# PSUM bank reassignment for the query/key projection and the expert ranks, with the ranks moved one step later and the K constant rows filled inside the pipeline

A Trainium2 kernel in raw Bass, reviewed for correctness before it was run.

## The reference

~~~python
import numpy as np
import jax
import jax.numpy as jnp
def _softmax(x, axis=-1):
    return jax.nn.softmax(x, axis=axis)
def _gelu(x):
    return jax.nn.gelu(x, approximate=True)
def _silu(x):
    return jax.nn.silu(x)
def _sigmoid(x):
    return jax.nn.sigmoid(x)
def _layernorm(x, axis=-1, eps=1e-05):
    m = jnp.mean(x, axis=axis, keepdims=True)
    v = jnp.var(x, axis=axis, keepdims=True)
    return (x - m) / jnp.sqrt(v + eps)
def _scatter_add(tgt, idx, src, axis=0):
    return tgt.at[idx].add(src)
def _segment_sum(src, seg, n):
    return jax.ops.segment_sum(src, seg, n)
kernel_name = 'mk_audio_tower_d1_tok_audfeat512_r4_d1231c'
def setup_inputs(seed: int=0):
    np.random.seed(seed)
    _w = jnp.asarray
    def _rec_inputs():
        import jax
        import jax.numpy as jnp
        _rk = jax.random.key(seed)
        x = -0.000125008 + 0.999885 * jax.random.normal(jax.random.fold_in(_rk, 1), (32, 256, 128), jnp.float32)
        return x
    x = _rec_inputs()
    def _L0_tok_setup():
        import jax, jax.numpy as jnp
        import numpy as np
        OFFSETS = np.array([-2, -1, 0, 1, 2], dtype=np.int32)
        STRIDE = 1
        def _valid_window_indices(T):
            t = np.arange(0, T, STRIDE, dtype=np.int32)
            idx = t[:, None] + OFFSETS[None, :]
            valid = np.all((idx >= 0) & (idx < T), axis=1)
            return jnp.asarray(idx[valid])
        key = jax.random.key(seed)
        kx, kw = jax.random.split(key)
        B, T, F, K, U = (32, 512, 128, len(OFFSETS), 128)
        x = jax.random.normal(kx, (B, T, F), dtype=jnp.float32)
        W = jax.random.normal(kw, (K * F, U), dtype=jnp.float32) * (1.0 / np.sqrt(K * F))
        b = jnp.zeros((U,), dtype=jnp.float32)
        return {'x': x, 'W': W, 'b': b}
    _L0_tok_all = _L0_tok_setup()
    _L0_tok_in = {k: v for k, v in _L0_tok_all.items() if k in ('W', 'b')}
    del _L0_tok_all
    def _L0_attn_setup():
        import jax, jax.numpy as jnp
        import numpy as np
        EPS = 1e-05
        key = jax.random.key(seed)
        ks = jax.random.split(key, 5)
        B, T, D = (2, 1024, 128)
        x = jax.random.normal(ks[0], (B, T, D), dtype=jnp.float32)
        w_qkv = jax.random.normal(ks[1], (D, 3 * D), dtype=jnp.float32) * (1.0 / np.sqrt(D))
        w_out = jax.random.normal(ks[2], (D, D), dtype=jnp.float32) * (1.0 / np.sqrt(D))
        b_out = jnp.zeros((D,), dtype=jnp.float32)
        gamma = jnp.ones((D,), dtype=jnp.float32)
        beta = jnp.zeros((D,), dtype=jnp.float32)
        return {'x': x, 'w_qkv': w_qkv, 'w_out': w_out, 'b_out': b_out, 'gamma': gamma, 'beta': beta}
    _L0_attn_all = _L0_attn_setup()
    _L0_attn_in = {k: v for k, v in _L0_attn_all.items() if k in ('w_qkv', 'w_out', 'b_out', 'gamma', 'beta')}
    del _L0_attn_all
    def _L0_ffn_setup():
        import jax, jax.numpy as jnp
        import numpy as np
        B, S, H, E, F = (4, 512, 128, 8, 128)
        key = jax.random.key(seed)
        k = jax.random.split(key, 7)
        x = jax.random.normal(k[0], (B, S, H), dtype=jnp.float32)
        Wr = jax.random.normal(k[1], (H, E), dtype=jnp.float32) / np.sqrt(H)
        br = jnp.zeros((E,), dtype=jnp.float32)
        W1 = jax.random.normal(k[2], (E, H, F), dtype=jnp.float32) / np.sqrt(H)
        b1 = jnp.zeros((E, F), dtype=jnp.float32)
        W2 = jax.random.normal(k[3], (E, F, H), dtype=jnp.float32) / np.sqrt(F)
        b2 = jnp.zeros((E, H), dtype=jnp.float32)
        return {'x': x, 'Wr': Wr, 'br': br, 'W1': W1, 'b1': b1, 'W2': W2, 'b2': b2}
    _L0_ffn_all = _L0_ffn_setup()
    _L0_ffn_in = {k: v for k, v in _L0_ffn_all.items() if k in ('Wr', 'br', 'W1', 'b1', 'W2', 'b2')}
    del _L0_ffn_all
    return {'x': x, 'L0_tok_W': _L0_tok_in['W'], 'L0_tok_b': _L0_tok_in['b'], 'L0_attn_w_qkv': _L0_attn_in['w_qkv'], 'L0_attn_w_out': _L0_attn_in['w_out'], 'L0_attn_b_out': _L0_attn_in['b_out'], 'L0_attn_gamma': _L0_attn_in['gamma'], 'L0_attn_beta': _L0_attn_in['beta'], 'L0_ffn_Wr': _L0_ffn_in['Wr'], 'L0_ffn_br': _L0_ffn_in['br'], 'L0_ffn_W1': _L0_ffn_in['W1'], 'L0_ffn_b1': _L0_ffn_in['b1'], 'L0_ffn_W2': _L0_ffn_in['W2'], 'L0_ffn_b2': _L0_ffn_in['b2']}
def reference(x, L0_tok_W, L0_tok_b, L0_attn_w_qkv, L0_attn_w_out, L0_attn_b_out, L0_attn_gamma, L0_attn_beta, L0_ffn_Wr, L0_ffn_br, L0_ffn_W1, L0_ffn_b1, L0_ffn_W2, L0_ffn_b2):
    import jax
    import jax.numpy as jnp
    def _L0_tok_ref(x, W, b):
        import jax, jax.numpy as jnp
        import numpy as np
        OFFSETS = np.array([-2, -1, 0, 1, 2], dtype=np.int32)
        STRIDE = 1
        def _valid_window_indices(T):
            t = np.arange(0, T, STRIDE, dtype=np.int32)
            idx = t[:, None] + OFFSETS[None, :]
            valid = np.all((idx >= 0) & (idx < T), axis=1)
            return jnp.asarray(idx[valid])
        B, T, F = x.shape
        idx = _valid_window_indices(T)
        win = x[:, idx, :]
        Tp, K = idx.shape
        win = win.reshape(B, Tp, K * F)
        return jnp.einsum('btd,du->btu', win, W) + b
    def _L0_attn_ref(x, w_qkv, w_out, b_out, gamma, beta):
        import jax, jax.numpy as jnp
        import numpy as np
        EPS = 1e-05
        B, T, D = x.shape
        H = 8
        hd = D // H
        scale = 1.0 / jnp.sqrt(jnp.asarray(hd, x.dtype))
        residual = x
        mu = jnp.mean(x, axis=-1, keepdims=True)
        var = jnp.mean((x - mu) ** 2, axis=-1, keepdims=True)
        xn = (x - mu) / jnp.sqrt(var + EPS) * gamma + beta
        qkv = (xn @ w_qkv).reshape(B, T, 3, H, hd)
        q, k, v = (qkv[:, :, 0], qkv[:, :, 1], qkv[:, :, 2])
        attn = jnp.einsum('bthd,bshd->bhts', q, k) * scale
        causal = jnp.triu(jnp.ones((T, T), dtype=bool), k=1)
        attn = jnp.where(causal[None, None], -jnp.inf, attn)
        attn = jax.nn.softmax(attn, axis=-1)
        out = jnp.einsum('bhts,bshd->bthd', attn, v).reshape(B, T, D)
        out = out @ w_out + b_out
        return out + residual
    def _L0_ffn_ref(x, Wr, br, W1, b1, W2, b2):
        import jax, jax.numpy as jnp
        import numpy as np
        B, S, H, E, F = (4, 512, 128, 8, 128)
        b, s, h = x.shape
        xt = x.reshape(-1, h)
        logits = xt @ Wr + br
        probs = jax.nn.softmax(logits, axis=-1)
        G = jnp.max(probs, axis=-1)
        idx = jnp.argmax(probs, axis=-1)
        h1 = jax.nn.relu(jnp.einsum('nh,ehf->nef', xt, W1) + b1)
        eo = jnp.einsum('nef,efh->neh', h1, W2) + b2
        Eout = jnp.take_along_axis(eo, idx[:, None, None], axis=1)[:, 0, :]
        y = G[:, None] * Eout
        return y.reshape(b, s, h)
    h = _L0_tok_ref(x, L0_tok_W, L0_tok_b)
    h = h + _L0_attn_ref(_layernorm(h, axis=-1), L0_attn_w_qkv, L0_attn_w_out, L0_attn_b_out, L0_attn_gamma, L0_attn_beta)
    h = h + _L0_ffn_ref(_layernorm(h, axis=-1), L0_ffn_Wr, L0_ffn_br, L0_ffn_W1, L0_ffn_b1, L0_ffn_W2, L0_ffn_b2)
    return h
_drawn_inputs = setup_inputs
def setup_inputs(seed=0):
    import zlib
    import numpy as np
    out = dict(_drawn_inputs(seed))
    spreads = {'L0_tok_b': (0.0, 0.1),
     'L0_attn_b_out': (0.0, 0.1),
     'L0_attn_gamma': (1.0, 0.2),
     'L0_attn_beta': (0.0, 0.1),
     'L0_ffn_br': (0.0, 0.1),
     'L0_ffn_b1': (0.0, 0.569),
     'L0_ffn_b2': (0.0, 0.415)}
    factors = {}
    for name, (base, spread) in spreads.items():
        noise = np.random.default_rng([zlib.crc32(name.encode()), seed]).standard_normal(out[name].shape)
        drawn = base * np.exp(spread * noise) if base else spread * noise
        out[name] = jnp.asarray(drawn.astype(out[name].dtype))
    for name, factor in factors.items():
        out[name] = (out[name] * factor).astype(out[name].dtype)
    return out
~~~

## The kernel before

This version passed the check below.

Parts that the change does not touch are left out, as marked.

~~~python
from contextlib import ExitStack
import concourse.bass as bass
from concourse import mybir
F32 = mybir.dt.float32
BF16 = mybir.dt.bfloat16
I32 = mybir.dt.int32
ALU = mybir.AluOpType
ACT = mybir.ActivationFunctionType
AX = mybir.AxisListType
EPS = 1e-5
HEADS = 8
NEG = -1e30
UNROLL = 4
def build(nc, x, tok_w, tok_b, w_qkv, w_out, b_out, gamma, beta, w_r, b_r, w_1, b_1, w_2, b_2, out):
    NB, TIN, D = x.shape
    TAPS = tok_w.shape[0] // D
    T = TIN - TAPS + 1
    HALF = T // 2
    HD = D // HEADS
    E = w_r.shape[1]
    TOKENS = NB * T
    TRI = 3 * HALF
    REC = 2 * D + 2
    GATE, IDCOL = 2 * D, 2 * D + 1
    BIN = 64 * 128
    TILES = TOKENS // 128 + E - 1
    PAD_TILE = E * BIN // 128
    NO_TOKEN = 1 << 20
    PARTS = 3
    ROWS = 6 * HD
    STACKS = [(0, 0, 1, 1), (1, 0, 3, 0), (0, 2 * HD, 1, 1), (1, 2 * HD, 4, 0), (0, 4 * HD, 0, 2), (1, 4 * HD, 3, 2)]
    MROWS = ROWS + PARTS
    LAST = 7
    assert TOKENS % 128 == 0 and T % 2 == 0 and TOKENS + 128 <= BIN and D == 128 and E == 8
    bins = nc.dram_tensor("bins", [E * BIN + 128, REC], F32, kind="Internal").ap()
    splits = nc.dram_tensor("splits", [2, 2 * PARTS, 128, T], BF16, kind="Internal").ap()
    with ExitStack() as ctx:
        def sb(name, shape, dt=F32):
            return ctx.enter_context(nc.sbuf_tensor(name, shape, dt))
        def sem(name):
            return ctx.enter_context(nc.semaphore(name))
# ... lines 42 to 51 left out
        W_COLS = 3 * D + 1
# ... lines 53 to 95 left out
        Q = sb("Q", [128, 4, HEADS, T], BF16)
        K = sb("K", [128, 4, HEADS, T], BF16)
        V = sb("V", [128, 4, 2, HEADS, 32])
# ... lines 99 to 103 left out
        P = sb("P", [128, HEADS, TRI])
# ... lines 105 to 127 left out
        RING, Y_RING, GROUP = 16, 8, 4
# ... lines 129 to 151 left out
        ps = ctx.enter_context(nc.psum_tensor("ps", [128, 8, 512], F32))
# ... lines 153 to 205 left out
        def wait_apart(eng):
            eng.sem_inc(passed_waits, 1)
        def wait(eng, s, b, per=1, upto=None, rows=NB):
            upto = per if upto is None else upto
            if isinstance(b.k, int):
                n, upto = (b.n, upto) if b.n < rows else (rows - 1, per)
                if per * n + upto > 0:
                    eng.wait_ge(s, per * n + upto)
            else:
                eng.wait_ge(s, b.k * (per * b.unroll) + (per * b.r + upto))
                if eng is nc.sync:
                    wait_apart(eng)
# ... lines 218 to 267 left out
        def _(sp):
# ... lines 269 to 291 left out
            def step(i):
# ... lines 293 to 304 left out
                if b.live():
                    wait(sp, nmT_sb, b)
                    wait(sp, trn_ps, b.lag(4), per=HEADS)
                    sp.dma_start(Q[ROWS:MROWS, b.r % 4], nmaxT[:, b.r % 2, :]).then_inc(max_in[b.r % 2], 16)
                b = i.lag(1)
                if b.live():
                    d, c = b.r % 2, b.r % 4
                    wait(sp, trn_ps, b.lag(4), per=HEADS)
                    for n, (operand, first_row, where, other) in enumerate(STACKS):
                        if n == 0:
# ... lines 315 to 343 left out
        def _(pool):
# ... lines 345 to 374 left out
            def keep_causal(b, hd):
                wait(pool, exp_sb, b, per=HEADS, upto=hd + 1)
                wait_apart(pool)
                v = P[0:HALF, hd, :]
# ... lines 379 to 381 left out
            def norm_factors(b):
                c = b.r % 2
                wait(pool, mv_sb, b)
                wait(pool, z_sb, b.lag(2), per=2)
                wait(pool, base_part, b.lag(1), per=2)
                wait_apart(pool)
                g.tensor_scalar(var_e[0:HALF, 0:2], mv[0:HALF, c, :, 1], 1.0, EPS, ALU.mult, ALU.add)
                g.tensor_scalar(neg_m[0:HALF], mv[0:HALF, c, :, 0], -1.0, 0.0, ALU.mult, ALU.add)
                g.tensor_scalar(var_e[0:HALF, 2:4], mv[0:HALF, c, :, 1], 1.0 + EPS, EPS * EPS, ALU.mult,
                                ALU.add).then_inc(pool_var, 1)
                wait(pool, pool_var, b)
                g.tensor_tensor(rstd[0:HALF, c, :], var_e[0:HALF], neg_half[0:HALF], ALU.pow).then_inc(pool_rstd, 1)
                wait(pool, pool_rstd, b)
                g.tensor_tensor(neg_mr[0:HALF], neg_m[0:HALF], rstd[0:HALF, c, 0:2], ALU.mult)
                g.tensor_scalar(one_r[0:HALF], rstd[0:HALF, c, 0:2], 1.0, 1.0, ALU.mult, ALU.add).then_inc(pool_sc, 1)
            def add_bias(b):
                wait(pool, base_part, b, per=2)
                if isinstance(b.k, int) and b.n == 0:
                    pool.wait_ge(s_setup, 1)
                g.tensor_tensor(base[0:HALF, b.ap, :, :].rearrange("p a c u -> p (a c u)"),
                                base_h[0:HALF].rearrange("p c u -> p (c u)"),
                                o_bias[0:HALF].rearrange("p c u -> p (c u)"), ALU.add).then_inc(base_sb, 1)
            def norm_factor2(b):
                c = b.r % 2
                wait(pool, mv2_sb, b)
                wait(pool, z3_sb, b.lag(2), per=2)
                wait_apart(pool)
                g.tensor_scalar(neg_m2[0:HALF], mv2[0:HALF, c, :, 0], -1.0, 0.0, ALU.mult, ALU.add)
                g.tensor_scalar(var2_e[0:HALF], mv2[0:HALF, c, :, 1], 1.0, EPS, ALU.mult, ALU.add).then_inc(pool_var2, 1)
                wait(pool, pool_var2, b)
                g.tensor_tensor(rstd2[0:HALF, c, :], var2_e[0:HALF], neg_half[0:HALF, 0:2], ALU.pow).then_inc(pool_rstd2, 1)
                wait(pool, pool_rstd2, b)
                g.tensor_tensor(neg_mz2[0:HALF, c], neg_m2[0:HALF], rstd2[0:HALF, c], ALU.mult).then_inc(rstd2_sb, 1)
            def scatter(b, n):
                c = b.r % 4
                if n == 0:
                    wait(pool, slot_sb, b)
                    wait(pool, gate_sb, b)
                    wait(pool, id_sb, b)
                    wait(pool, z3_sb, b, per=2)
                    wait_apart(pool)
                g.indirect_dma_start(bins, bass.IndirectOffsetOnAxis(ap=slot[0:HALF, c, n:n + 1], axis=0),
                                     rec[0:HALF, c, n, :], None, bounds_check=E * BIN - 1,
                                     oob_is_err=False).then_inc(scattered[b.r % 4], 16)
            def step(i):
                b, r, q = i.lag(4), i.lag(6), i.lag(7)
# ... lines 428 to 441 left out
            def step_b(t):
# ... lines 443 to 445 left out
                g.indirect_dma_start(out.rearrange("b t u -> (b t) u"),
                                     bass.IndirectOffsetOnAxis(ap=tile_in[:, t.r % RING, IDCOL:REC].bitcast(I32), axis=0),
                                     y[:, c, :], None, bounds_check=TOKENS - 1,
                                     oob_is_err=False).then_inc(y_out[c], 16)
            pipeline_b(pool, step_b, upto=3, lag=3)
        @block.scalar
        def _(act):
            a = nc.scalar
            def exp_scores(b, hd):
                wait(act, trn_ps, b, per=HEADS, upto=hd + 1)
                wait(act, av_ps, b.lag(1), per=HEADS, upto=hd + 1)
                a.activation(P[0:HALF, hd, :], ps[0:HALF, TRN + hd % 2, 0:TRI], ACT.Exp).then_inc(exp_sb, 1)
            def xT_copy(b):
                wait(act, xT_ps, b)
                wait(act, conv_ps, b.lag(2))
                a.copy(xT[:, b.r % 2, :], ps[:, M0, 0:TIN]).then_inc(xT_sb, 1)
            def zT_copy(b):
                wait(act, zT_ps, b)
                wait(act, v_ps, b.lag(2))
                a.copy(zT[:, b.r % 2, :], ps[:, M1, 0:T]).then_inc(zT_sb, 1)
            def qk_copy(b):
                c = b.r % 2
                if isinstance(b.k, int) and b.n == 0:
                    act.wait_ge(s_setup, 1)
                wait(act, qk_ps, b)
                wait(act, rest1, b.lag(2))
                for n in range(2):
                    a.activation(qk[:, c, n, :], ps[:, M1, n * T:(n + 1) * T], ACT.Identity,
                                 bias=qk_bias[:, n:n + 1]).then_inc(qk_sb, 1)
                wait(act, qk_sb, b, per=2)
                wait_dma(act, split_out, b.lag(2), dmas=2)
                a.copy(split(c, 0), qk[:, c]).then_inc(part1, 1)
            def second_parts(b):
                wait(act, rest1, b)
                a.copy(split(b.r % 2, 1), rest[:, b.r % 2]).then_inc(part2, 1)
            def v_copy(b):
                wait(act, v_ps, b)
                wait(act, av_ps, b.lag(4), per=HEADS)
                a.copy(V[0:HALF, b.r % 4, :, :, 0:HD].rearrange("p c h d -> p (c h) d"),
                       ps[0:HALF, M0, 0:2 * D].rearrange("p (c d) -> p c d", d=HD)).then_inc(v_sb, 1)
            def nmaxT_copy(b):
                wait(act, nmT_ps, b)
                wait_dma(act, max_in, b.lag(2))
                a.copy(nmaxT[:, b.r % 2, :], ps[0:PARTS * HEADS, MID, 0:T // 2 + 0].bitcast(BF16)[:, 0:T]).then_inc(nmT_sb, 1)
            def oT_copy(b):
                wait(act, av_ps, b, per=HEADS)
                wait(act, o_ps, b.lag(1))
                a.copy(oT[:], ps[:, AV, 0:2 * T].rearrange("p (c t) -> p c t", c=2)).then_inc(oT_sb, 1)
            def cT_copy(b):
                wait(act, cT_ps, b)
                wait(act, proj_ps, b.lag(2))
                a.copy(cT[:, b.r % 2, :], ps[:, M0, 0:T]).then_inc(cT_sb, 1)
            def z3T_copy(b):
                wait(act, z3T_ps, b)
                wait(act, lg_ps, b.lag(2))
                a.copy(z3T[:, b.r % 2, :], ps[:, M0, 0:T]).then_inc(z3T_sb, 1)
            def residual(b):
                c = b.r % 2
# ... lines 504 to 557 left out
                    wait(act, tT_ps, t, rows=TILES)
                    wait(act, hid_ps, t.lag(2), rows=TILES)
                    a.copy(tT[:, t.r % 2, :], ps[:, 0 + t.r % 2, 0:128]).then_inc(tT_sb, 1)
                b = t.lag(1)
                if b.live(TILES):
                    wait(act, hid_ps, b, rows=TILES)
                    wait(act, y_ps, b.lag(2), rows=TILES)
                    a.activation(hidT[:, b.r % 2, :], ps[:, 2 + b.r % 2, 0:128], ACT.Relu,
                                 bias=expert[:, b.r % 4, 3 * D:W_COLS]).then_inc(hid_sb, 1)
            pipeline_b(act, step_b, upto=1)
        @block.vector
        def _(dve):
            v = nc.vector
            v.memset(ones_row[:], 1.0).then_inc(s_fill, 1)
            v.memset(V[:], 0.0).then_inc(s_fill, 1)
            v.memset(K[ROWS:MROWS], 1.0).then_inc(s_fill, 1)
            v.memset(w_r_sb[:, E:D], 0.0).then_inc(s_fill, 1)
            v.memset(blank[:, 0:IDCOL], 0.0).then_inc(s_fill, 1)
            v.memset(blank[:, IDCOL:REC].bitcast(I32), NO_TOKEN).then_inc(s_fill, 1)
            dve.wait_ge(s_fill, 6)
            v.memset(V[:, :, :, :, HD:HD + 1], 1.0).then_inc(s_fill, 1)
            dve.wait_ge(loads, 16 * 7)
            for n in range(2):
                v.tensor_copy(w_raw[:, n, :].rearrange("p (d h) -> p d h", h=HEADS),
                              w_qkv_sb[:, n * D:(n + 1) * D].rearrange("p (h d) -> p d h", h=HEADS)).then_inc(s_setup_pe, 1)
            scale = float(HD) ** -0.5
            v.tensor_scalar(gamma_q[:], gamma_sb[:], scale, None, ALU.mult).then_inc(s_setup_pe, 1)
            dve.wait_ge(s_setup_pe, 3)
            v.tensor_scalar(w_q[:], w_raw[:, 0, :], gamma_q[:, 0:1], None, ALU.mult)
            v.tensor_scalar(w_k[:], w_raw[:, 1, :], gamma_sb[:, 0:1], None, ALU.mult)
            v.tensor_scalar(w_v[:], w_qkv_sb[:, 2 * D:3 * D], gamma_sb[:, 0:1], None, ALU.mult)
            dve.wait_ge(tokeniser_in, 32)
            def fold_biases():
                dve.wait_ge(s_ptail, 1)
                v.tensor_scalar(qk_bias[:, 0:1], ps[:, 4, 0:1], scale, None, ALU.mult)
                v.tensor_copy(qk_bias[:, 1:2], ps[:, 4, 1:2])
                v.tensor_copy(v_bias[:], ps[:, 4, 2:3]).then_inc(s_setup_pe, 1)
                dve.wait_ge(s_ptail, 2)
                v.tensor_tensor(o_bias_row[:], ps[0:1, 5, 0:D], b_out_sb[:], ALU.add).then_inc(s_setup_pe, 1)
                dve.wait_ge(s_ptail, 3)
                v.tensor_copy(o_bias[:, 0, :], ps[:, 4, 0:D])
                v.tensor_copy(o_bias[:, 1, :], ps[:, 4, 0:D]).then_inc(s_setup, 1)
                dve.wait_ge(s_const, 1)
            def row_max(b, hd):
                wait(dve, nat_ps, b, per=HEADS, upto=hd + 1)
                v.tensor_reduce(nmax3[0:HALF, b.r % 2, hd, :],
                                ps[0:HALF, NAT + hd % 2, 0:TRI].rearrange("p (c s) -> p c s", c=3),
                                AX.X, ALU.max, negate=True).then_inc(max_sb, 1)
            def negate_max(b):
                c = b.r % 2
                wait(dve, max_sb, b, per=HEADS)
                v.tensor_copy(nmax[0:HALF, 0, :], nmax3[0:HALF, c, :, 0])
                v.tensor_tensor(nmax[0:HALF, 1, :], nmax3[0:HALF, c, :, 1], nmax3[0:HALF, c, :, 2], ALU.min).then_inc(nm_sb, 1)
# ... lines 611 to 620 left out
            def max_part2(b):
                wait(dve, nmp2, b)
                v.tensor_tensor(nmax_parts[0:HALF, b.r % 2, :, 2, :], nmax_rest[0:HALF], nmax_parts[0:HALF, b.r % 2, :, 1, :],
                                ALU.subtract).then_inc(nmp3, 1)
            def third_parts(b):
                wait(dve, part2, b)
                wait_dma(dve, third_out, b.lag(2))
                v.tensor_tensor(split(b.r % 2, 2), rest[:, b.r % 2], split(b.r % 2, 1),
                                ALU.subtract).then_inc(part3, 1)
            def first_rest(b):
                c = b.r % 2
                wait(dve, part1, b)
                wait(dve, part3, b.lag(2))
                v.tensor_tensor(rest[:, c], qk[:, c], split(c, 0), ALU.subtract).then_inc(rest1, 1)
            def tokens(b):
                wait(dve, conv_ps, b)
                wait(dve, base_part, b.lag(2), per=2)
                v.tensor_tensor(h[0:HALF, b.r % 2], ps[0:HALF, M1, 0:2 * D].rearrange("p (c u) -> p c u", c=2),
                                tok_b_sb[0:HALF, None, :].to_broadcast([HALF, 2, D]), ALU.add).then_inc(h_sb, 1)
            def token_stats(b):
                wait(dve, h_sb, b)
                for n in range(2):
                    v.bn_stats(stats[0:HALF, n, :], h[0:HALF, b.r % 2, n, :]).then_inc(st1, 1)
            def token_moments(b):
                c = b.r % 2
                wait(dve, st1, b, per=2)
                wait_apart(dve)
                v.bn_aggr(mv[0:HALF, c, 0, :], stats[0:HALF, 0, :])
# ... lines 649 to 660 left out
            def divide(b):
# ... lines 662 to 664 left out
                v.tensor_tensor(cn[0:HALF, b.r % 2].rearrange("p c (h d) -> p (c h) d", d=HD), o[:, :, 0:HD],
                                rsum[0:HALF, :, None].to_broadcast([HALF, 16, HD]), ALU.mult).then_inc(cn_sb, 1)
            def residual(b):
                wait(dve, proj_ps, b)
                wait(dve, base_sb, b)
                wait_dma(dve, scattered, b.lag(4), dmas=2)
                v.tensor_tensor(rec[0:HALF, b.r % 4, :, D:2 * D], ps[0:HALF, M0, 0:2 * D].rearrange("p (c u) -> p c u", c=2),
                                base[0:HALF, b.ap, :, :].rearrange("p a c u -> p (a c) u"), ALU.add).then_inc(h2_sb, 1)
            def residual_stats(b):
                wait(dve, h2_sb, b)
                for n in range(2):
                    v.bn_stats(stats2[0:HALF, n, :], rec[0:HALF, b.r % 4, n, D:2 * D]).then_inc(st2, 1)
            def residual_moments(b):
                c = b.r % 2
                wait(dve, st2, b, per=2)
                wait_apart(dve)
                v.bn_aggr(mv2[0:HALF, c, 0, :], stats2[0:HALF, 0, :])
                v.bn_aggr(mv2[0:HALF, c, 1, :], stats2[0:HALF, 1, :]).then_inc(mv2_sb, 1)
            def logit_bias(b):
                wait(dve, lg_ps, b)
                v.tensor_tensor(lg[0:HALF], ps[0:HALF, M1, 0:2 * D].rearrange("p (c u) -> p c u", c=2)[:, :, 0:E],
                                b_r_sb[0:HALF, None, :].to_broadcast([HALF, 2, E]), ALU.add).then_inc(lg_sb, 1)
            def logit_max(b):
                wait(dve, lg_sb, b)
# ... lines 689 to 704 left out
                wait(dve, rank_ps, b.lag(2))
                v.tensor_tensor(onehot[0:HALF, b.r % 2], hit[0:HALF], first[0:HALF, :, None].to_broadcast([HALF, 2, E]),
                                ALU.is_equal).then_inc(onehot_sb, 1)
            def record_id(b):
                v.tensor_copy(rec[0:HALF, b.r % 4, :, IDCOL].bitcast(I32), token[0:HALF]).then_inc(id_sb, 1)
                v.tensor_scalar(token[0:HALF], token[0:HALF], float(T), None, ALU.add).then_inc(token_moved, 1)
            def exp_sum(b):
                wait(dve, lexp_sb, b)
                v.tensor_reduce(lsum[0:HALF], lexp[0:HALF, b.r % 2], AX.X, ALU.add).then_inc(lsum_sb, 1)
            def record_gate(b):
                wait(dve, lsum_sb, b)
                v.reciprocal(rec[0:HALF, b.r % 4, :, GATE], lsum[0:HALF]).then_inc(gate_sb, 1)
            def positions(b):
                wait(dve, rank_ps, b)
                wait(dve, slots_moved, b.lag(1))
                v.tensor_tensor(pos[0:HALF], ps[0:HALF, MID, 0:2 * E].rearrange("p (c e) -> p c e", e=E),
                                next_slot[0:HALF, None, :].to_broadcast([HALF, 2, E]), ALU.add).then_inc(pos_sb, 1)
            def own_position(b):
                wait(dve, pos_sb, b)
                v.tensor_tensor(next_slot[0:HALF], ps[0:HALF, MID, 2 * E:3 * E], next_slot[0:HALF], ALU.add).then_inc(slots_moved, 1)
                v.tensor_tensor(pos_own[0:HALF], pos[0:HALF], onehot[0:HALF, b.r % 2], ALU.mult).then_inc(own_sb, 1)
            def slot_sum(b):
                wait(dve, own_sb, b)
                v.tensor_reduce(slot_f[0:HALF], pos_own[0:HALF], AX.X, ALU.add).then_inc(slotf_sb, 1)
            def slot_number(b):
                wait(dve, slotf_sb, b)
                v.tensor_copy(slot[0:HALF, b.r % 4, :], slot_f[0:HALF]).then_inc(slot_sb, 1)
            def step(i):
                j, n, u, r, q = i.lag(1), i.lag(2), i.lag(5), i.lag(6), i.lag(7)
                def turn(*work):
                    for stage, b, *rest_of in work:
                        if b.live():
                            stage(b, *rest_of)
                turn((positions, q), (own_position, q), (row_max, n, 0), (slot_sum, q), (third_parts, j))
                turn((row_max, n, 1), (slot_number, q))
                turn((tokens, i), (row_max, n, 2), (token_stats, i), (token_moments, i))
                if isinstance(i.k, int) and i.n == 0:
                    fold_biases()
                turn((row_max, n, 3))
                turn((prob_sums, u), (divide, u), (row_max, n, 4), (logit_bias, r), (normalise, i, 0), (logit_max, r),
                     (normalise, i, 1), (logit_diff, r))
                turn((row_max, n, 5), (hits, r), (record_id, r))
                turn((first_hit, r), (row_max, n, 6), (one_expert, r), (exp_sum, r))
                turn((residual, u), (row_max, n, 7), (residual_stats, u), (negate_max, n), (residual_moments, u), (max_part0, n),
                     (record_gate, r), (max_rest, n), (first_rest, i), (max_part1, n))
                turn((max_part2, n))
            pipeline(dve, step)
            chain = [0]
            def link(ins):
                chain[0] += 1
                ins.then_inc(s_plan2, 1)
                dve.wait_ge(s_plan2, chain[0])
            dve.wait_ge(slots_moved, NB)
            v.tensor_copy(tail_i[:], next_slot[0:1]).then_inc(s_tail, 1)
            link(v.tensor_tensor(count_i[:], next_slot[0:1], bin_start[0:1], ALU.subtract))
            link(v.tensor_scalar(tiles_i[:], count_i[:], 7, None, ALU.logical_shift_right))
            link(v.tensor_copy(tiles_f[:], tiles_i[:]))
            link(v.tensor_tensor_scan(tiles_end[:], one_e[:], tiles_f[:], 0.0, ALU.mult, ALU.add))
            v.tensor_scalar(skip[:], tiles_f[:], -1.0, float(BIN // 128), ALU.mult, ALU.add)
            link(v.tensor_tensor(passed[:], tiles_end[:, None, :].to_broadcast([1, TILES, E]),
                                 tile_no[:, :, None].to_broadcast([1, TILES, E]), ALU.is_le))
            link(v.tensor_tensor(skipped[:], passed[:], skip[:, None, :].to_broadcast([1, TILES, E]), ALU.mult))
            link(v.tensor_reduce(start_f[:], skipped[:], AX.X, ALU.add))
            link(v.tensor_tensor(row_f[:], tile_no[:], start_f[:], ALU.add))
            v.tensor_scalar(row_i[:], row_f[:], float(PAD_TILE), None, ALU.min).then_inc(s_plan, 1)
# ... lines 770 to 775 left out
            def step_b(t, e=None):
# ... lines 777 to 780 left out
                if b.live(TILES):
                    wait(dve, y_ps, b, rows=TILES)
                    wait(dve, y_sb, b.lag(2), rows=TILES)
                    v.tensor_tensor(y_part[:, b.r % 2, :], ps[:, 6 + b.r % 2, 0:D],
                                    expert[:, b.r % 4, 2 * D:3 * D], ALU.add).then_inc(y_half, 1)
                b = t.lag(4)
                if b.live(TILES):
# ... lines 788 to 791 left out
                    v.scalar_tensor_tensor(y[:, b.r % Y_RING, :], y_part[:, b.r % 2, :], tile_in[:, b.r % RING, GATE:GATE + 1],
                                           tile_in[:, b.r % RING, D:2 * D], ALU.mult, ALU.add).then_inc(y_sb, 1)
            pipeline_b(dve, step_b, upto=4, table=expert_i, max_val=E - 1)
        @block.tensor
        def _(pe):
            mm, tp = nc.tensor.matmul, nc.tensor.transpose
            def fold_biases():
                pe.wait_ge(loads, 16 * 7)
                pe.wait_ge(s_setup_pe, 3)
                pe.wait_ge(s_const, 1)
                mm(ps[:, 4, 0:1], w_raw[:, 0, :], beta_sb[:], start=True, stop=True)
                mm(ps[:, 4, 1:2], w_raw[:, 1, :], beta_sb[:], start=True, stop=True)
                mm(ps[:, 4, 2:3], w_qkv_sb[:, 2 * D:3 * D], beta_sb[:], start=True, stop=True).then_inc(s_ptail, 1)
                pe.wait_ge(s_setup_pe, 4)
                mm(ps[0:1, 5, 0:D], v_bias[:], w_out_sb[:], start=True, stop=True).then_inc(s_ptail, 1)
                pe.wait_ge(s_setup_pe, 5)
                mm(ps[:, 4, 0:D], ones_row[:], o_bias_row[:], start=True, stop=True).then_inc(s_ptail, 1)
                pe.wait_ge(s_setup, 1)
            def x_transpose(b):
                wait_dma(pe, x_in, b)
                wait(pe, v_sb, b.lag(2))
                wait(pe, z3T_sb, b.lag(7))
                for n in range(2):
                    last = tp(ps[:, M0, n * 128:(n + 1) * 128], xt[:, b.r % 4, n, :], ident[:])
                last.then_inc(xT_ps, 1)
            def conv(b, n):
                if n == 0:
                    wait(pe, xT_sb, b)
                    wait(pe, qk_sb, b.lag(1), per=2)
                for k in range(TAPS):
                    last = mm(ps[0:HALF, M1, n * D:(n + 1) * D], xT[:, b.r % 2, n * HALF + k:(n + 1) * HALF + k],
                              tok_w_sb[:, k, :], start=(k == 0), stop=(k == TAPS - 1))
                if n == 1:
                    last.then_inc(conv_ps, 1)
            def z_transpose(b):
                wait(pe, z_sb, b, per=2)
                wait(pe, lg_sb, b.lag(6))
                for n in range(2):
                    last = tp(ps[:, M1, n * HALF:(n + 1) * HALF], z[0:HALF, b.r % 2, n, :], ident[0:HALF, 0:HALF])
                last.then_inc(zT_ps, 1)
            def project_qk(b):
                wait(pe, zT_sb, b)
                for n, w in enumerate((w_q, w_k)):
                    last = mm(ps[:, M1, n * T:(n + 1) * T], w[:], zT[:, b.r % 2, :], start=True, stop=True)
                last.then_inc(qk_ps, 1)
            def project_v(b):
                wait(pe, h2_sb, b.lag(5))
                wait(pe, xT_sb, b.lag(-1))
                for n in range(2):
                    last = mm(ps[0:HALF, M0, n * D:(n + 1) * D], zT[:, b.r % 2, n * HALF:(n + 1) * HALF], w_v[:],
                              start=True, stop=True)
                last.then_inc(v_ps, 1)
            def scores(b, hd):
                if hd == 0:
                    wait_dma(pe, stack_in, b, dmas=len(STACKS))
                c, bank = b.r % 4, NAT + hd % 2
                wait(pe, max_sb, b, per=HEADS, upto=hd - 1)
                mm(ps[0:HALF, bank, 0:HALF], Q[0:ROWS, c, hd, 0:HALF], K[0:ROWS, c, hd, 0:HALF], start=True, stop=False,
                   skip_group_check=True)
                mm(ps[0:HALF, bank, HALF:TRI], Q[0:ROWS, c, hd, HALF:T], K[0:ROWS, c, hd, :], start=False, stop=False,
                   skip_group_check=True)
                mm(bass_diag(ps[0:HALF, bank, 0:TRI]), ident_bf[0:HALF, 0:HALF], causal[0:HALF], start=False, stop=True,
                   skip_group_check=True).then_inc(nat_ps, 1)
            def scores_T(b, hd):
                if hd == 0:
                    wait_dma(pe, max_in, b)
                c, bank = b.r % 4, TRN + hd % 2
                wait(pe, exp_sb, b, per=HEADS, upto=hd - 1)
                mm(ps[0:HALF, bank, 0:T], K[0:MROWS, c, hd, 0:HALF], Q[0:MROWS, c, hd, :], start=True, stop=True,
                   skip_group_check=True)
                mm(ps[0:HALF, bank, T:TRI], K[0:MROWS, c, hd, HALF:T], Q[0:MROWS, c, hd, HALF:T], start=False, stop=True,
                   skip_group_check=True).then_inc(trn_ps, 1)
            def values(b, hd):
                if hd == 0:
                    wait(pe, oT_sb, b.lag(1))
                    wait(pe, v_sb, b)
                wait(pe, sel_sb, b, per=HEADS, upto=hd + 1)
                c, s, j = b.r % 4, hd // 4, 32 * (hd % 4)
                mm(ps[j:j + 32, AV, s * T:(s + 1) * T], V[0:HALF, c, 0, hd, :], P[0:HALF, hd, 0:T], start=True, stop=False,
                   skip_group_check=True)
                mm(ps[j:j + 32, AV, s * T + HALF:(s + 1) * T], V[0:HALF, c, 1, hd, :], P[0:HALF, hd, T:TRI],
                   start=False, stop=True, skip_group_check=True).then_inc(av_ps, 1)
            def max_transpose(b):
                wait(pe, nmp3, b)
                wait(pe, slots_moved, b.lag(4))
                wait(pe, cn_sb, b.lag(3))
                wait(pe, nmT_sb, b.lag(1))
                for n in range(2):
                    last = tp(ps[0:PARTS * HEADS, MID, n * HALF // 2:(n + 1) * HALF // 2].bitcast(BF16),
                              nmax_parts[0:HALF, b.r % 2, n].rearrange("p s h -> p (s h)"), ident_bf[0:HALF, 0:HALF])
                last.then_inc(nmT_ps, 1)
            def heads_transpose(b):
                wait(pe, oT_sb, b)
                wait(pe, nmT_sb, b.lag(-2))
                wait(pe, slots_moved, b.lag(2))
                for n in range(2):
                    for s in range(2):
                        last = tp(ps[0:HALF, MID, (2 * n + s) * 128:(2 * n + s + 1) * 128],
                                  oT[:, s, n * HALF:(n + 1) * HALF], ident[:])
                last.then_inc(o_ps, 1)
            def c_transpose(b):
                wait(pe, cn_sb, b)
                wait(pe, xT_sb, b.lag(-6))
                wait(pe, z3T_sb, b.lag(1))
                for n in range(2):
                    last = tp(ps[:, M0, n * HALF:(n + 1) * HALF], cn[0:HALF, b.r % 2, n, :], ident[0:HALF, 0:HALF])
                last.then_inc(cT_ps, 1)
            def project_out(b):
                wait(pe, cT_sb, b)
                for n in range(2):
                    last = mm(ps[0:HALF, M0, n * D:(n + 1) * D], cT[:, b.r % 2, n * HALF:(n + 1) * HALF], w_out_sb[:],
                              start=True, stop=True)
                last.then_inc(proj_ps, 1)
            def z3_transpose(b):
                wait(pe, z3_sb, b, per=2)
                wait(pe, v_sb, b.lag(-5))
                wait(pe, h2_sb, b)
                for n in range(2):
                    last = tp(ps[:, M0, n * HALF:(n + 1) * HALF], rec[0:HALF, b.r % 4, n, 0:D], ident[0:HALF, 0:HALF])
                last.then_inc(z3T_ps, 1)
            def logits(b):
                wait(pe, z3T_sb, b)
                wait(pe, h_sb, b.lag(-6))
                for n in range(2):
                    last = mm(ps[0:HALF, M1, n * D:(n + 1) * D], z3T[:, b.r % 2, n * HALF:(n + 1) * HALF], w_r_sb[:],
                              start=True, stop=True)
                last.then_inc(lg_ps, 1)
            def ranks(b):
                wait(pe, onehot_sb, b)
                wait(pe, cn_sb, b.lag(-1))
                wait(pe, slots_moved, b.lag(1))
                oh = onehot[0:HALF, b.r % 2]
                mm(ps[0:HALF, MID, 0:2 * E], before[0:HALF], oh.rearrange("p c e -> p (c e)"), start=True, stop=False,
                   skip_group_check=True)
                mm(ps[0:HALF, MID, E:2 * E], ones_bf[0:HALF], oh[:, 0, :], start=False, stop=True, skip_group_check=True)
                for n in range(2):
                    last = mm(ps[0:HALF, MID, 2 * E:3 * E], ones_bf[0:HALF], oh[:, n, :], start=False, stop=(n == 1),
                              skip_group_check=True)
                last.then_inc(rank_ps, 1)
            pe.wait_ge(s_ident, 1)
            x_transpose(Row(0, 0))
            pe.wait_ge(tokeniser_in, 32)
            def step(i):
                j, n, s, b, u, r = i.lag(1), i.lag(2), i.lag(3), i.lag(4), i.lag(5), i.lag(6)
                for hd in range(HEADS):
                    if b.live():
                        scores_T(b, hd)
                    if n.live():
                        scores(n, hd)
                    if hd == 0 and i.live():
                        conv(i, 0)
                    if hd == 1:
                        if i.live():
                            conv(i, 1)
                        if s.live():
                            max_transpose(s)
                        if isinstance(i.k, int) and i.n == 0:
                            fold_biases()
                    if hd == 2 and j.live():
                        project_v(j)
                    if hd == 3:
# ... lines 953 to 955 left out
                            heads_transpose(u)
                    if hd == 4:
                        if i.lag(-1).live():
                            x_transpose(i.lag(-1))
                        if r.live():
                            logits(r)
                    if hd == 5 and u.live():
                        c_transpose(u)
                    if hd == 6 and i.live():
                        z_transpose(i)
                    if hd < 2:
                        if u.live():
                            values(u, hd + 6)
                    elif b.live():
                        values(b, hd - 2)
                    if hd == 6:
                        if u.live():
                            project_out(u)
                        if i.live():
                            project_qk(i)
                    if hd == 7 and r.live():
                        ranks(r)
            pipeline(pe, step)
            pe.wait_ge(loads, 16 * 11)
            tp(ps[:, 0, 0:E], b_1_rows[:], ident[0:E, 0:E]).then_inc(b1T_ps, 1)
            pe.wait_ge(b1T_sb, 1)
            def step_b(t):
                if t.live(TILES):
                    wait_dma(pe, t_in, t, rows=TILES)
                    wait(pe, tT_sb, t.lag(2), rows=TILES)
                    tp(ps[:, 0 + t.r % 2, 0:128], tile_in[:, t.r % RING, 0:D], ident[:]).then_inc(tT_ps, 1)
                b = t.lag(1)
                if b.live(TILES):
                    c = b.r % 2
                    wait(pe, expert_sb, b, rows=TILES)
                    wait(pe, tT_sb, b, rows=TILES)
                    wait(pe, hid_sb, b.lag(2), rows=TILES)
                    mm(ps[:, 2 + c, 0:128], expert[:, b.r % 4, 0:D], tT[:, c, :], start=True, stop=True).then_inc(hid_ps, 1)
                b = t.lag(2)
                if b.live(TILES):
                    c = b.r % 2
                    wait(pe, hid_sb, b, rows=TILES)
                    wait(pe, y_half, b.lag(2), rows=TILES)
                    mm(ps[:, 6 + c, 0:D], hidT[:, c, :], expert[:, b.r % 4, D:2 * D], start=True, stop=True).then_inc(y_ps, 1)
            pipeline_b(pe, step_b, upto=2)
_INS = ["x", "L0_tok_W", "L0_tok_b", "L0_attn_w_qkv", "L0_attn_w_out", "L0_attn_b_out", "L0_attn_gamma", "L0_attn_beta",
        "L0_ffn_Wr", "L0_ffn_br", "L0_ffn_W1", "L0_ffn_b1", "L0_ffn_W2", "L0_ffn_b2"]
def kernel(**inputs):
# ... lines 1004 to 1009 left out
    for name in _INS:
        a = _np.ascontiguousarray(inputs[name])
        arrays[f"in_{name}_dram"] = a
        args.append(nc.dram_tensor(f"in_{name}_dram", a.shape, _mybir.dt.from_np(a.dtype), kind="ExternalInput").ap())
# ... lines 1014 to 1016 left out
    args.append(nc.dram_tensor("out_0_dram", shape, _mybir.dt.float32, kind="ExternalOutput").ap())
# ... lines 1018 to 1021 left out
~~~

## The change

The change takes the query/key projection out of bank `M1`, so that the next row's convolution no longer waits for ScalarE to copy it out. The projection now uses `MID`, and the expert ranks that lived in `MID` move to `M0` and to the start of the following step. Vector work at the start of a step is reordered so that the first row maximum and the third parts fill the latency of the slot computation. The fill of K's constant rows leaves the setup and goes into the first two pipeline steps, where VectorE has time to spare.

~~~diff
--- before.py
+++ after.py
@@ -469,9 +469,9 @@
                     act.wait_ge(s_setup, 1)
                 wait(act, qk_ps, b)
                 wait(act, rest1, b.lag(2))
                 for n in range(2):
-                    a.activation(qk[:, c, n, :], ps[:, M1, n * T:(n + 1) * T], ACT.Identity,
+                    a.activation(qk[:, c, n, :], ps[:, MID, n * T:(n + 1) * T], ACT.Identity,
                                  bias=qk_bias[:, n:n + 1]).then_inc(qk_sb, 1)
                 wait(act, qk_sb, b, per=2)
                 wait_dma(act, split_out, b.lag(2), dmas=2)
                 a.copy(split(c, 0), qk[:, c]).then_inc(part1, 1)
@@ -569,13 +569,12 @@
         def _(dve):
             v = nc.vector
             v.memset(ones_row[:], 1.0).then_inc(s_fill, 1)
             v.memset(V[:], 0.0).then_inc(s_fill, 1)
-            v.memset(K[ROWS:MROWS], 1.0).then_inc(s_fill, 1)
             v.memset(w_r_sb[:, E:D], 0.0).then_inc(s_fill, 1)
             v.memset(blank[:, 0:IDCOL], 0.0).then_inc(s_fill, 1)
             v.memset(blank[:, IDCOL:REC].bitcast(I32), NO_TOKEN).then_inc(s_fill, 1)
-            dve.wait_ge(s_fill, 6)
+            dve.wait_ge(s_fill, 5)
             v.memset(V[:, :, :, :, HD:HD + 1], 1.0).then_inc(s_fill, 1)
             dve.wait_ge(loads, 16 * 7)
             for n in range(2):
                 v.tensor_copy(w_raw[:, n, :].rearrange("p (d h) -> p d h", h=HEADS),
@@ -716,13 +715,13 @@
                 v.reciprocal(rec[0:HALF, b.r % 4, :, GATE], lsum[0:HALF]).then_inc(gate_sb, 1)
             def positions(b):
                 wait(dve, rank_ps, b)
                 wait(dve, slots_moved, b.lag(1))
-                v.tensor_tensor(pos[0:HALF], ps[0:HALF, MID, 0:2 * E].rearrange("p (c e) -> p c e", e=E),
+                v.tensor_tensor(pos[0:HALF], ps[0:HALF, M0, 0:2 * E].rearrange("p (c e) -> p c e", e=E),
                                 next_slot[0:HALF, None, :].to_broadcast([HALF, 2, E]), ALU.add).then_inc(pos_sb, 1)
             def own_position(b):
                 wait(dve, pos_sb, b)
-                v.tensor_tensor(next_slot[0:HALF], ps[0:HALF, MID, 2 * E:3 * E], next_slot[0:HALF], ALU.add).then_inc(slots_moved, 1)
+                v.tensor_tensor(next_slot[0:HALF], ps[0:HALF, M0, 2 * E:3 * E], next_slot[0:HALF], ALU.add).then_inc(slots_moved, 1)
                 v.tensor_tensor(pos_own[0:HALF], pos[0:HALF], onehot[0:HALF, b.r % 2], ALU.mult).then_inc(own_sb, 1)
             def slot_sum(b):
                 wait(dve, own_sb, b)
                 v.tensor_reduce(slot_f[0:HALF], pos_own[0:HALF], AX.X, ALU.add).then_inc(slotf_sb, 1)
@@ -734,16 +733,18 @@
                 def turn(*work):
                     for stage, b, *rest_of in work:
                         if b.live():
                             stage(b, *rest_of)
-                turn((positions, q), (own_position, q), (row_max, n, 0), (slot_sum, q), (third_parts, j))
-                turn((row_max, n, 1), (slot_number, q))
+                turn((row_max, n, 0), (positions, q), (third_parts, j), (own_position, q))
+                turn((slot_sum, q), (row_max, n, 1), (slot_number, q))
                 turn((tokens, i), (row_max, n, 2), (token_stats, i), (token_moments, i))
                 if isinstance(i.k, int) and i.n == 0:
                     fold_biases()
                 turn((row_max, n, 3))
                 turn((prob_sums, u), (divide, u), (row_max, n, 4), (logit_bias, r), (normalise, i, 0), (logit_max, r),
                      (normalise, i, 1), (logit_diff, r))
+                if isinstance(i.k, int) and i.n < 2:
+                    v.memset(K[ROWS:MROWS, 2 * i.n:2 * i.n + 2], 1.0).then_inc(s_fill, 1)
                 turn((row_max, n, 5), (hits, r), (record_id, r))
                 turn((first_hit, r), (row_max, n, 6), (one_expert, r), (exp_sum, r))
                 turn((residual, u), (row_max, n, 7), (residual_stats, u), (negate_max, n), (residual_moments, u), (max_part0, n),
                      (record_gate, r), (max_rest, n), (first_rest, i), (max_part1, n))
@@ -816,9 +817,9 @@
                 last.then_inc(xT_ps, 1)
             def conv(b, n):
                 if n == 0:
                     wait(pe, xT_sb, b)
-                    wait(pe, qk_sb, b.lag(1), per=2)
+                    wait(pe, zT_sb, b.lag(1))
                 for k in range(TAPS):
                     last = mm(ps[0:HALF, M1, n * D:(n + 1) * D], xT[:, b.r % 2, n * HALF + k:(n + 1) * HALF + k],
                               tok_w_sb[:, k, :], start=(k == 0), stop=(k == TAPS - 1))
                 if n == 1:
@@ -830,12 +831,16 @@
                     last = tp(ps[:, M1, n * HALF:(n + 1) * HALF], z[0:HALF, b.r % 2, n, :], ident[0:HALF, 0:HALF])
                 last.then_inc(zT_ps, 1)
             def project_qk(b):
                 wait(pe, zT_sb, b)
+                wait(pe, cn_sb, b.lag(5))
+                wait(pe, nmT_sb, b.lag(3))
+                wait(pe, qk_sb, b.lag(1), per=2)
                 for n, w in enumerate((w_q, w_k)):
-                    last = mm(ps[:, M1, n * T:(n + 1) * T], w[:], zT[:, b.r % 2, :], start=True, stop=True)
+                    last = mm(ps[:, MID, n * T:(n + 1) * T], w[:], zT[:, b.r % 2, :], start=True, stop=True)
                 last.then_inc(qk_ps, 1)
             def project_v(b):
+                wait(pe, slots_moved, b.lag(6))
                 wait(pe, h2_sb, b.lag(5))
                 wait(pe, xT_sb, b.lag(-1))
                 for n in range(2):
                     last = mm(ps[0:HALF, M0, n * D:(n + 1) * D], zT[:, b.r % 2, n * HALF:(n + 1) * HALF], w_v[:],
@@ -872,9 +877,9 @@
                 mm(ps[j:j + 32, AV, s * T + HALF:(s + 1) * T], V[0:HALF, c, 1, hd, :], P[0:HALF, hd, T:TRI],
                    start=False, stop=True, skip_group_check=True).then_inc(av_ps, 1)
             def max_transpose(b):
                 wait(pe, nmp3, b)
-                wait(pe, slots_moved, b.lag(4))
+                wait(pe, qk_sb, b.lag(-2), per=2)
                 wait(pe, cn_sb, b.lag(3))
                 wait(pe, nmT_sb, b.lag(1))
                 for n in range(2):
                     last = tp(ps[0:PARTS * HEADS, MID, n * HALF // 2:(n + 1) * HALF // 2].bitcast(BF16),
@@ -882,9 +887,9 @@
                 last.then_inc(nmT_ps, 1)
             def heads_transpose(b):
                 wait(pe, oT_sb, b)
                 wait(pe, nmT_sb, b.lag(-2))
-                wait(pe, slots_moved, b.lag(2))
+                wait(pe, cn_sb, b.lag(1))
                 for n in range(2):
                     for s in range(2):
                         last = tp(ps[0:HALF, MID, (2 * n + s) * 128:(2 * n + s + 1) * 128],
                                   oT[:, s, n * HALF:(n + 1) * HALF], ident[:])
@@ -917,23 +922,22 @@
                               start=True, stop=True)
                 last.then_inc(lg_ps, 1)
             def ranks(b):
                 wait(pe, onehot_sb, b)
-                wait(pe, cn_sb, b.lag(-1))
-                wait(pe, slots_moved, b.lag(1))
+                wait(pe, h2_sb, b.lag(-1))
                 oh = onehot[0:HALF, b.r % 2]
-                mm(ps[0:HALF, MID, 0:2 * E], before[0:HALF], oh.rearrange("p c e -> p (c e)"), start=True, stop=False,
+                mm(ps[0:HALF, M0, 0:2 * E], before[0:HALF], oh.rearrange("p c e -> p (c e)"), start=True, stop=False,
                    skip_group_check=True)
-                mm(ps[0:HALF, MID, E:2 * E], ones_bf[0:HALF], oh[:, 0, :], start=False, stop=True, skip_group_check=True)
-                for n in range(2):
-                    last = mm(ps[0:HALF, MID, 2 * E:3 * E], ones_bf[0:HALF], oh[:, n, :], start=False, stop=(n == 1),
+                mm(ps[0:HALF, M0, E:2 * E], ones_bf[0:HALF], oh[:, 0, :], start=False, stop=True, skip_group_check=True)
+                for n in range(2):
+                    last = mm(ps[0:HALF, M0, 2 * E:3 * E], ones_bf[0:HALF], oh[:, n, :], start=False, stop=(n == 1),
                               skip_group_check=True)
                 last.then_inc(rank_ps, 1)
             pe.wait_ge(s_ident, 1)
             x_transpose(Row(0, 0))
             pe.wait_ge(tokeniser_in, 32)
             def step(i):
-                j, n, s, b, u, r = i.lag(1), i.lag(2), i.lag(3), i.lag(4), i.lag(5), i.lag(6)
+                j, n, s, b, u, r, q = i.lag(1), i.lag(2), i.lag(3), i.lag(4), i.lag(5), i.lag(6), i.lag(7)
                 for hd in range(HEADS):
                     if b.live():
                         scores_T(b, hd)
                     if n.live():
@@ -967,15 +971,15 @@
                         if u.live():
                             values(u, hd + 6)
                     elif b.live():
                         values(b, hd - 2)
+                    if hd == 0 and q.live():
+                        ranks(q)
                     if hd == 6:
                         if u.live():
                             project_out(u)
                         if i.live():
                             project_qk(i)
-                    if hd == 7 and r.live():
-                        ranks(r)
             pipeline(pe, step)
             pe.wait_ge(loads, 16 * 11)
             tp(ps[:, 0, 0:E], b_1_rows[:], ident[0:E, 0:E]).then_inc(b1T_ps, 1)
             pe.wait_ge(b1T_sb, 1)
~~~

## The check

The check is the build for the chip, then a run in the instruction-level simulator with its race detector on. The run must end, and the outputs must be finite and agree with the reference within bounds. The ways it can end:

A. it passes
B. a data race: two accesses to the same memory (SBUF, PSUM or DRAM) that nothing orders, a PSUM bank conflict among them
C. a semaphore race: a wait that different increments can meet, or an increment or clear that is not ordered with a wait and can change what the wait sees
D. deadlock or hang: instructions wait on each other for ever, whether the build finds the cycle, the simulator stops, or the run times out
E. NaN or inf turns up in an output or on the way
F. wrong values: finite, but they differ from the reference by more than the check allows
G. a read of memory that was never written or still holds another tile's data, or an access out of bounds
H. the build refuses the kernel: no space, an operand or instruction that the hardware rules do not allow, or a check of the builder such as low-precision accumulation
I. the chip stops the program with an error

## The review, before the run

Row indices below are for PE step i: j=i-1, n=i-2, s=i-3, b=i-4, u=i-5, r=i-6, q=i-7, with NB=32.

**M1.** The writers are now conv(i), logits(r) and z_transpose(i).
- conv waits for `zT_sb` of i-1, which project_qk(i-1) has already waited for.
- logits waits for `h_sb` of i.
- z_transpose waits for `lg_sb` of i-6.
- In the drain, logits(i-7) is covered because ranks(i-7) waits for `onehot_sb`, which follows the logit read. Safe.

**MID.** The order is max_transpose(s) at hd 1, heads_transpose(u) at hd 3, project_qk(i) at hd 6.
- max_transpose waits for `qk_sb` at `b.lag(-2)`, which is i-1. Once no projection is live it relies on `cn_sb` at `b.lag(3)`, which is i-6.
- heads_transpose waits for `nmT_sb` of i-3 and `cn_sb` of i-6.
- project_qk waits for `cn_sb` of i-5, `nmT_sb` of i-3 and `qk_sb` of i-1. Fill, steady state and drain are all covered.

**M0.** The order is ranks(q) at hd 0, project_v(j) at hd 2, z3_transpose(r) at hd 3, x_transpose(i+1), c_transpose(u), project_out(u).
- ranks waits for `h2_sb` at `b.lag(-1)`, which is i-6, the reader of the last project_out. Safe.
- project_v waits for `slots_moved` at `b.lag(6)`, which is i-7, so VectorE has read the ranks. Safe while j is live.
- z3_transpose waits only for `z3_sb` of i-6, `v_sb` at `b.lag(-5)` and `h2_sb` of i-6. It has no `slots_moved` wait and borrows project_v's.

**The drain.** From i=33 on, j is not live, so project_v disappears and `v_sb` clamps to row 31. ranks(q) is then directly followed in `M0` by z3_transpose(r).
- At i=33, scores(n,3) waits for `row_max(n, 1)`, which VectorE issues after `own_position`. That orders the pair by luck.
- For i=34 to 37, n is dead as well. PE's remaining waits before z3_transpose rest on `onehot_sb`, `h2_sb`, `exp_sb`, `sel_sb`, `max_in`, `nmp3`, `qk_sb`, `nmT_sb`, `v_sb`, `oT_sb`, or `cn_sb` of i-6. None of these follows this step's `own_position(q)`.
- `z3_sb` of i-6 descends from `mv2_sb` of the previous VectorE step, through Pool and ScalarE.
- At i=34, VectorE reads `ps[0:HALF, M0, 0:24]` for row 27 while z3_transpose(28) writes `M0` columns 0:252 on all partitions. Nothing visible orders the two. Only an omitted Pool order that puts scatter(q) ahead of norm_factor2(r) would, and that is unlikely.
- Before the change the ranks lived in `MID`, so this pair did not exist.

**End of the first phase.** After ranks(31) at i=38, PE waits only for `loads` and then transposes into bank 0. If `M0` is bank 0, that is a second unordered pair. The bank constants are not shown.

**K fill.** Slots 0,1 are filled at step 0 and slots 2,3 at step 1. The first reader is scores_T(0) at step 4, which waits for `max_in`. That descends from VectorE's `nmp3` at step 2, so it is ordered. Rows 96:99 do not overlap rows 0:96, which the stack DMAs fill. `s_fill` counts 5, then 6, then 7 and 8. A hidden setup wait for 7 would be a hang risk.

**Deadlock.** `third_parts(j)` now precedes `own_position(q)`, which gates project_v(j). This is fine if ScalarE runs second_parts(j) before v_copy(j), as the data flow suggests. ranks needs only VectorE's previous step.

**Numerics.** The rank group still opens with `start=True`. By the Trainium skill's PSUM page that clears the bank's written bits in the quadrants written, so the first `start=False` matmul into columns `2 * E:3 * E` overwrites, while the `start=False` matmuls onto columns already written in the group add. `onehot` reuse waits for `rank_ps` at lag 2, which still precedes it.

The least trusted place is z3_transpose in the drain, after ranks in `M0`.

A 0.20, B 0.64, C 0.03, D 0.07, E 0.01, F 0.03, G 0.01, H 0.01, I 0.00

Forecast: B

## The result

The version failed with a data race.

~~~text
PsumBankConflict: PSUM bank conflict (core 0): PE WRITE(ps) and the earlier DVE READ(ps) both use PSUM bank 6, partitions 0-31, and nothing orders them: the earlier instruction is DVE instruction #1376 and engine PE is only synchronized with DVE instructions through #1374. Two engines may not access one 2048-byte PSUM bank within the same 32-partition quadrant at the same time, reads included and whether or not their bytes overlap (here partitions 0-125 on DVE and 0-127 on PE): the bank is one single-ported RAM per partition and the hardware does not arbitrate. On trn2 the NEFF runs to completion and NRT reports TRAINIUM_NC_ERROR_TYPE_PSUM_COLLISION (NRT_EXEC_COMPLETED_WITH_ERR, code 1004), a colliding read can return corrupted data and a colliding Activation or DVE write is mostly dropped; measured for every pairing of a PE write, an Activation read or write and a DVE read or write in one block, clean across quadrants and across banks. Order the two with a semaphore wait, or put them on different banks. (neuron-cc's scheduler fences such pairs, in a pass concourse does not run; Tile serializes the accesses to each PSUM bank.)
Prior Instruction I-5544 : DVE TensorTensor wait:S[pos_sb]>=28 out=[dt.float32@next_slot_set:[[8, 126], [1, 8]]] in=[dt.float32@ps_set+3088:[[4096, 126], [1, 8]], dt.float32@next_slot_set:[[8, 126], [1, 8]]] op=AluOpType.add  update:S[slots_moved]++1
Current Instruction I-9059 :  PE Matmult wait:S[h2_sb]>=29 out=[dt.float32@ps_set+3072:[[4096, 128], [1, 126]]] in=[dt.float32@ident_set:[[128, 126], [1, 126]], dt.float32@rec_set:[[2064, 126], [1, 128]]] start_tensor_calc=True stop_tensor_calc=True is_transpose=True tile_size=(128, 128) tile_position=(0, 0) 
~~~

## The repair

A later version passed the same check. Against the failing version:

~~~diff
--- before.py
+++ after.py
@@ -903,18 +903,19 @@
                 last.then_inc(cT_ps, 1)
             def project_out(b):
                 wait(pe, cT_sb, b)
                 for n in range(2):
                     last = mm(ps[0:HALF, M0, n * D:(n + 1) * D], cT[:, b.r % 2, n * HALF:(n + 1) * HALF], w_out_sb[:],
                               start=True, stop=True)
                 last.then_inc(proj_ps, 1)
             def z3_transpose(b):
                 wait(pe, z3_sb, b, per=2)
+                wait(pe, slots_moved, b.lag(1))
                 wait(pe, v_sb, b.lag(-5))
                 wait(pe, h2_sb, b)
                 for n in range(2):
                     last = tp(ps[:, M0, n * HALF:(n + 1) * HALF], rec[0:HALF, b.r % 4, n, 0:D], ident[0:HALF, 0:HALF])
                 last.then_inc(z3T_ps, 1)
             def logits(b):
                 wait(pe, z3T_sb, b)
                 wait(pe, h_sb, b.lag(-6))
                 for n in range(2):
~~~

## Why

The change puts the expert ranks in bank `M0` and issues them at the start of the next step: `if hd == 0 and q.live(): ranks(q)`. VectorE reads them in `positions` and `own_position`. On PE, the only new wait that protects this read from the next `M0` write is in `project_v`: `wait(pe, slots_moved, b.lag(6))`. For j = i-1 that names row i-7, which is q, so it suffices while `project_v(j)` runs. But `project_v` is called under `if hd == 2 and j.live()`. The rows run to 31, so from step 33 on the wait is gone, while ranks continue to step 38.

The message gives the trip. `wait(dve, pos_sb, b)` in `own_position` waits for n + 1, and the tool shows `S[pos_sb]>=28`, so it is row 27. `wait(pe, h2_sb, b)` shows `S[h2_sb]>=29`, so the PE instruction is `z3_transpose` of row 28. Both belong to step 34: 34-7 = 27 and 34-6 = 28. The offset 3072 is six banks of 512, so `M0` is bank 6. The read at 3088 is columns 16 to 23, `2 * E:3 * E`. The transpose writes columns 0 to 125, so the bytes overlap as well as the bank.

At step 34 PE issues `ranks(27)`, then finds `project_v(33)` not live, then reaches `z3_transpose(28)`.
- Its `h2_sb` comes from VectorE's step 33.
- Its `z3_sb` descends from `residual_moments(28)`, also VectorE's step 33.
- Its `v_sb` clamps to row 31.
- `max_transpose(31)` waits for `nmp3`, set by `max_part2` at the end of VectorE's step 33.

None of these reaches `own_position(27)`, the second stage VectorE runs in step 34. This fits "through #1374" against #1376: `max_part2`, then `positions`, then the `next_slot` add, if separate waits are not counted. That numbering is an inference.

Step 33 escapes because row 31 is still being scored. `scores(n, 3)` waits for `row_max(n, 1)`, which VectorE issues after `own_position`.

Before the change the ranks were in `MID`, so `z3_transpose` had no such reader to respect.

The repair is one line in `z3_transpose`: `wait(pe, slots_moved, b.lag(1))`. For row 28 it waits for `slots_moved` to reach 28. That increment sits on the very `next_slot` add which the message names. The read by `positions` is earlier still, since `own_position` waits for `pos_sb`. The wait names the last reader of the ranks, which in these drain steps is the last reader of the bank before the transpose, so it is a real cure. In full steps it asks for the same value as `project_v` and changes nothing; from step 34 to 37 it is the one wait in the printed code that orders the pair. At row 0 the count works out to 0 and no wait is issued.

The repair leaves the move of the projection to `MID`, its `cn_sb`, `nmT_sb` and `qk_sb` waits, the K fill and the reordering of VectorE as they were, and that version passed. None of them is the cause.

The run stopped at the first conflict. It does not show whether steps 35 to 37 would have been reported too, though the same reasoning applies to them. The call of `z3_transpose` itself stands in lines left out.

## On a chip

It could do harm on the chip. The Trainium skill's page "PSUM — Partial Sum Buffer" says that a TensorE write and a VectorE read on one bank and quadrant at once raise `PSUM_COLLISION`, end with status 1004 and mostly return wrong data to the reader. By the code, `next_slot` and the slots of later rows would then be wrong; whether the two really meet in time is not shown.

## The review in hindsight

The review chose B and named the pair, the step and the rows that the tool reported. The deciding step was to ask where each `M0` writer gets its protection once stages stop being live: "It has no `slots_moved` wait and borrows project_v's." It then followed the drain past `project_v`, saw why step 33 is still ordered, and listed PE's remaining waits at step 34, finding that none follows `own_position(q)`.

Its reservation about an order hidden in Pool's omitted lines was fair and turned out empty. Its second suspect, the transpose into bank 0 after the last ranks, rested on `M0` being bank 0. The bank constants were left out, and the message puts `M0` at bank 6, so that pair does not exist.

## What to carry to other kernels

When a software pipeline gives a PSUM bank a new user, list the bank's users in issue order and give each writer its own wait on every earlier reader on another engine, or prove which earlier stage supplies it. Then repeat the list for the fill and drain steps with the dead stages struck out. A wait inside a stage that stops early does not cover reads made after that stage's last run, as this run showed at step 34.
